# A change to a kernel

A Trainium2 kernel in raw Bass. Each change is traced through the code before it is run; then its result is given, and at the end why.

## The inputs

From the reference program:

~~~python
kernel_name = 'mk_flamingo_gated_d1_seqx_r4_4e5f4d'
~~~

The reference program's inputs, by name, type and shape:

~~~text
x: float32 [8, 256, 512]
ctx_2048: float32 [8, 256, 512]
mask_BxS2_bk0: bool [8, 256]
g_xattn: float32 [1]
g_ffn: float32 [1]
L0_ffn_w_router: float32 [8, 512]
L0_ffn_w_gate: float32 [8, 192, 512]
L0_ffn_w_up: float32 [8, 192, 512]
L0_ffn_w_down: float32 [8, 512, 192]
~~~

## The kernel

This version passes the check below. Parts that the changes do not touch are left out, as marked.

~~~python
import concourse.bass as bass
from concourse import mybir
from concourse.alu_op_type import AluOpType as ALU
from contextlib import ExitStack, nullcontext
B, S, D = 8, 256, 512
T = B * S
E, I = 8, 192
NTK = 16
NT = 39
NTP = 40
NF = 2 * T // 128
KC = 4
DW = 520
NB = 5
ROWS = T + 128 * NB
NU = 5 * E
NST = 8
SPLIT = [0, 1, 1, 3, 2, 3, 3, 2, 3, 3, 2, 3, 3, 3, 2, 3, 3]
EB = 4
NE = 4 * EB - 7
NEP = (NE + 3) // 4 * 4
NL = 32
NXT = 7
EPS = 1e-5
RB = 6
SIDES = [(2, 2, 5), (2, 2, 3), (1, 1, 2), (1, 1, 2), (2, 2, 2), (2, 2, 3), (1, 3, 4), (2, 1, 2)] + [(0, 0, 0)] * 31
AHEAD = 12
SCALE = float(D) ** -0.5
def flamingo(nc, x, ctxn, ctxt, mask, gates, wr, wgu, wd1, wd2, cst, cstb, out):
# ... lines 30 to 34 left out
    ACT = mybir.ActivationFunctionType
    AX = mybir.AxisListType
    x2s = nc.dram_tensor("x2s", [T, DW], fp32, kind="Internal").ap()
    ctx = ExitStack()
    with ctx:
        def sb(name, shape, dt=fp32, where=None):
            return (where or ctx).enter_context(nc.sbuf_tensor(name, shape, dt))
        def pb(name):
            return ctx.enter_context(nc.psum_tensor(name, [128, 512], fp32))
        def sem(name):
            return ctx.enter_context(nc.semaphore(name))
# ... lines 46 to 52 left out
        CS = sb("CS", [128, 525])
# ... lines 54 to 68 left out
        CB = sb("CB", [128, 272], bf16)
# ... lines 70 to 73 left out
        WR = sb("WR", [128, KC, E])
        rs1 = sb("rs1", [128, 16])
        rs2 = sb("rs2", [128, 16])
        nb1 = sb("nb1", [128, 16])
        nb2 = sb("nb2", [128, 16])
        mv1 = sb("mv1", [128, 16, 2])
        mv2 = sb("mv2", [128, 16, 2])
# ... lines 81 to 84 left out
        GB = sb("GB", [128, 10])
# ... lines 86 to 88 left out
        MS = sb("MS", [128, 8, 2, E], bf16)
        ERE = sb("ERE", [1, NEP], i32)
        ERL = sb("ERL", [1, NL], i32)
        IXE = sb("IXE", [128, NEP], i32)
        IXI = sb("IXI", [128, NL], i32)
        IXG = sb("IXG", [128, NL], i32)
        TF = sb("TF", [1, 30])
        TW = sb("TW", [1, 30])
        TE = sb("TE", [1, NE - 1])
        TV = sb("TV", [1, NE - 1])
        TNE = sb("TNE", [1, 1], i32)
        TN = sb("TN", [1, 2], i32)
        LN = sb("LN", [1, 1], i32)
        lnf = sb("lnf", [1, 1])
        Y2 = sb("Y2", [128, 2, D])
        Y2T = sb("Y2T", [128, KC, 128])
        WS = sb("WS", [128, 2, 512])
        TA = sb("TA", [128, 4, 128], f32r)
        TB = sb("TB", [128, 4, 128], f32r)
# ... lines 108 to 119 left out
        OH = sb("OH", [128, 2, 2, E])
# ... lines 121 to 128 left out
        sv = sb("sv", [128, 2])
        bad = sb("bad", [128, 1])
        jq = sb("jq", [128, 1])
        lql = sb("lql", [128, 1])
        inc = sb("inc", [128, E])
        sel = sb("sel", [128, NL])
        selE = sb("selE", [128, NL, E], bf16)
        eq8 = lte[:, 1, :]
        Tsb = sb("Tsb", [128, 128])
        zz = WS[:, 0, 0:NL]
        EJ = sb("EJ", [128, NTP, E])
        cj8 = sb("cj8", [128, 2, E])
        cj = sb("cj", [128, 4])
        a = ExitStack()
        X = sb("X", [128, NXT, D], where=a)
        CT = sb("CT", [128, 2, KC, S], where=a)
        CX = sb("CX", [128, 2, 2, D], where=a)
        XL = sb("XL", [128, D], where=a)
        XLT = sb("XLT", [128, 2, KC, 128], where=a)
        P = sb("P", [128, 2, S], where=a)
        PT = sb("PT", [128, 2, 2, 128], where=a)
        mbf = P[0:B, 0, :]
        a.close()
        b_ = ExitStack()
        NX = 6
        XG = sb("XG", [128, NX, DW], where=b_)
        sb("past_x", [128, NXT * D - NX * DW], where=b_)
        XTh = sb("XTh", [128, 2, KC, 128], f32r, where=b_)
        XTl = sb("XTl", [128, 2, KC, 128], f32r, where=b_)
        SG = sb("SG", [128, 2, I], where=b_)
        H = sb("H", [128, 2, 256], where=b_)
        HTh = sb("HTh", [128, 2, 2, 128], f32r, where=b_)
        HTl = sb("HTl", [128, 2, 2, 128], f32r, where=b_)
        sb("past_cx", [128, 128], where=b_)
        YT = sb("YT", [128, NB, D], where=b_)
        b_.close()
        A0, A1, S0, S1, PO, PL, PC, PTB = [pb(n) for n in ("A0", "A1", "S0", "S1", "PO", "PL", "PC", "PTB")]
        SC = [S0, S1]
        def xg(j):
            return (j + 2) % NX
        s_c = sem("s_c")
        s_m = sem("s_m")
        s_cb2 = sem("s_cb2")
        s_x = [sem(f"s_xb{i}") for i in range(NXT)]
        s_ct = [sem(f"s_ct{i}") for i in range(2)]
        s_cx = [sem(f"s_cx{i}") for i in range(2)]
        s_ws = [sem(f"s_ws{i}") for i in range(NST)]
        s_d = sem("s_d")
# ... lines 177 to 180 left out
        s_mb = sem("s_mb")
        s_st1 = sem("s_st1")
        s_rs1 = sem("s_rs1")
        s_xl = sem("s_xl")
        s_nb1 = sem("s_nb1")
# ... lines 186 to 194 left out
        s_x2 = sem("s_x2")
        s_st2 = sem("s_st2")
        s_rs2 = sem("s_rs2")
        s_y2 = sem("s_y2")
# ... lines 199 to 214 left out
        s_so = [sem(f"s_so{i}") for i in range(NXT)]
        s_sy = [sem(f"s_sy{i}") for i in range(2)]
# ... lines 217 to 248 left out
        s_y = sem("s_y")
        s_add = [sem(f"s_add{i}") for i in range(NB)]
        block = ctx.enter_context(nc.Block())
        def part(u):
            return u // 5, (u % 5 if u < NU - 5 else (u - 1) % 5)
        def wunit(u):
            e, n = part(u)
            if n < 3:
                c = slice(1536 * e + 512 * n, 1536 * e + 512 * n + 512)
                return wgu[3 * e + n], WGlf[:, c].bitcast(fp32), WGhf[:, c], WGlf[:, c]
            if n == 4:
                return wd2[e], WS[:, e % 2, :], WD2[:, e, :], WD2[64:128, e, :]
            return wd1[e], WD1l[:, e, :].bitcast(fp32), WD1h[:, e, :], WD1l[:, e, :]
        def units(s):
            return range(*[min(NU, sum(SPLIT[:max(0, n)])) for n in (s, s + 1)])
        STEPS = NTK + 9
        def tiles_of(eng):
            eng.wait_ge(s_ln, 1)
            return eng.value_load(LN[0:1, 0:1], min_val=NF, max_val=NT)
        def lives(eng, n, j):
            return eng.If(n > j) if j >= NF else nullcontext()
        @block.sync
        def _(sp):
            def loadx(k):
                if k >= NXT:
                    sp.wait_ge(s_so[k % NXT], 16 * (k // NXT))
                    sp.wait_ge(s_y2, k - NXT + 1)
                sp.dma_start(X[:, k % NXT, :], x[k // 2][:, k % 2, :]).then_inc(s_x[k % NXT], 16)
            def loadct(b):
                if b >= 2:
                    sp.wait_ge(s_sc, 2 * (b - 1))
                sp.dma_start(CT[:, b % 2, :, :], ctxt[b]).then_inc(s_ct[b % 2], 16)
            def loadcx(b):
                if b >= 2:
                    sp.wait_ge(s_pv, 2 * (b - 1))
                sp.dma_start(CX[:, b % 2, :, :], ctxn[b]).then_inc(s_cx[b % 2], 16)
            def rows(to, k):
                return to[k // 2 * S:(k // 2 + 1) * S, :].rearrange("(p i) d -> p i d", i=2)[:, k % 2, :]
            def loadw(u):
                if u >= NST:
                    sp.wait_ge(s_wh, u - NST + 1)
                if part(u)[1] == 4 and u >= 10:
                    sp.wait_ge(s_wl, 5 * part(u)[0] - 5)
                sp.dma_start(wunit(u)[1], wunit(u)[0]).then_inc(s_ws[u % NST], 16)
            loadx(0)
            sp.dma_start(CS[:, :], cst).then_inc(s_c, 16)
            sp.dma_start(mrow[:], mask).then_inc(s_m, 16)
            sp.dma_start(gr[:, :], gates).then_inc(s_m, 16)
            sp.dma_start(CB[:, :], cstb).then_inc(s_cb2, 16)
            loadx(1)
            loadct(0)
            loadcx(0)
            loadx(2)
            sp.dma_start(WR[:, :, :], wr).then_inc(s_cb2, 16)
            loadx(3)
            loadct(1)
            loadcx(1)
            for u in units(1):
                loadw(u)
            for k in range(4, NXT):
                loadx(k)
            for s in range(STEPS + 2):
                if s % 2 == 1 and 2 <= (s + 1) // 2 < B:
                    loadct((s + 1) // 2)
                if s % 2 == 0 and 2 <= s // 2 < B:
                    loadcx(s // 2)
                if NXT <= s + 3 < NTK:
                    loadx(s + 3)
                for u in units(s + 2):
                    loadw(u)
                k = s - 4
                if 0 <= k < NTK:
                    sp.wait_ge(s_y2, k + 1)
                    sp.dma_start(rows(x2s, k)[:, 0:D], Y2[:, k % 2, :]).then_inc(s_sy[k % 2], 16)
                k = s - 3
                if 0 <= k < NTK:
                    sp.wait_ge(s_x2, k + 1)
                    sp.dma_start(rows(out, k), X[:, k % NXT, :]).then_inc(s_so[k % NXT], 16)
                if s >= 9 and s % 2 == 1 and (s - 9) // 2 < B:
                    b = (s - 9) // 2
                    sp.wait_ge(s_cb, b + 1)
                    sp.dma_start(x2s[b * S:(b + 1) * S, D:DW].rearrange("(p i) d -> p i d", i=2),
                                 comb[:, 2 * b:2 * b + 2, :]).then_inc(s_scb[b >= EB], 16)
            live = tiles_of(sp)
            for i in range(NB):
                sp.wait_ge(s_add[i], 16 * ((NF + NB - 1 - i) // NB))
            for j in range(NF, NT):
                with lives(sp, live, j):
                    sp.wait_ge(s_add[j % NB], 16 * (j // NB + 1))
            for j in range(NT - NX, NT):
                with lives(sp, live, j - NX):
                    sp.wait_ge(s_g[j % NX], 16 * (j // NX + 1))
        @block.gpsimd
        def _(pool):
            pool.wait_ge(s_c, 16)
            last = [None]
            def settle():
                if last[0]:
                    pool.wait_ge(*last[0])
            def rstd(mv, k, rs, s_in, s_out):
                last[0] = (s_out, k + 1)
                pool.wait_ge(s_in, k + 1)
                pool.tensor_tensor(out=rs[:, k:k + 1], in0=mv[:, k, 1:2], in1=mhalf, op=ALU.pow).then_inc(s_out, 1)
            def lo(u):
                pool.wait_ge(s_wh, u + 1)
                _, raw, hi, low = wunit(u)
                half = part(u)[1] == 4
                p = slice(64, 128) if half else slice(0, 128)
                if half:
                    settle()
                pool.tensor_tensor(out=low, in0=raw[p], in1=hi[p].bitcast(fp32), op=ALU.subtract).then_inc(s_wl, 1)
                last[0] = (s_wl, u + 1)
                if half:
                    settle()
            def odds(b):
                pool.wait_ge(s_dd, b + 1)
                pool.wait_ge(s_cb, b)
                pool.tensor_tensor(out=e2[:, :, 0], in0=euler.to_broadcast([128, 2]), in1=dd[:, :, 0], op=ALU.pow)\
                    .then_inc(s_e2, 1)
            def gather(j):
                if j >= NX:
                    pool.wait_ge(s_tx, j - NX + 1)
                    pool.wait_ge(s_cj, j - NX + 1)
                rows, at = (x2s[0:EB * S, :], IXE[:, j:j + 1]) if j < NE else (x2s, IXG[:, j - NE:j - NE + 1])
                pool.indirect_dma_start(out=XG[:, xg(j), :], out_offset=None, in_=rows,
                                        in_offset=bass.IndirectOffsetOnAxis(ap=at, axis=0))\
                    .then_inc(s_g[j % NX], 16)
            def landed(n):
                for i in range(NB):
                    if (n + NB - 1 - i) // NB:
                        pool.wait_ge(s_add[i], 16 * ((n + NB - 1 - i) // NB))
            def stored(*tiles):
                pool.wait_ge(s_y2, max(tiles) + 1)
                for k in tiles:
                    pool.wait_ge(s_so[k % NXT], 16 * (k // NXT + 1))
            def fence(j):
                bits, i = (early, j - 1) if j < NE else (turns[(j - NE - 1) // 15], (j - NE - 1) % 15)
                with pool.If((bits & (1 << i)) != 0):
                    landed(j)
            rstd(mv1, 0, rs1, s_st1, s_rs1)
            rstd(mv1, 1, rs1, s_st1, s_rs1)
            for s in range(NTK + 3):
                for u in units(s - 1)[0:1]:
                    lo(u)
                if 0 <= s - 3 < NTK:
                    rstd(mv2, s - 3, rs2, s_st2, s_rs2)
                if s == NTK + 2:
                    odds(6)
                    stored(13)
                    gather(3)
                for u in units(s - 1)[1:]:
                    lo(u)
                if s + 2 < NTK:
                    rstd(mv1, s + 2, rs1, s_st1, s_rs1)
                if s == NTK:
                    pool.wait_ge(s_ixe, 1)
                    pool.wait_ge(s_sy[0], 16 * EB)
                    pool.wait_ge(s_sy[1], 16 * EB)
                    pool.wait_ge(s_scb[0], 16 * EB)
                    stored(9, 10)
                    gather(0)
                    stored(11)
                    gather(1)
                if s == NTK + 1:
                    stored(12)
                    gather(2)
            pool.wait_ge(s_tne, 1)
            early = pool.value_load(TNE[0:1, 0:1], min_val=0, max_val=(1 << 13) - 1)
            stored(14, 15)
            for j in range(4, NX):
                gather(j)
            live = None
            for j in range(NT):
                with lives(pool, live, j):
                    if j == 1:
                        odds(7)
                    pool.wait_ge(s_y, j + 1)
                    if j == NE:
                        landed(j)
                    elif j:
                        fence(j)
                    to = IXE[:, j:j + 1] if j < NE else IXI[:, j - NE:j - NE + 1]
                    pool.indirect_dma_start(out=out, out_offset=bass.IndirectOffsetOnAxis(ap=to, axis=0),
                                            in_=YT[:, j % NB, :], in_offset=None, compute_op=ALU.add)\
                        .then_inc(s_add[j % NB], 16)
                    if j + NX == NE:
                        pool.wait_ge(s_ixg, 1)
                        pool.wait_ge(s_sy[0], 16 * 8)
                        pool.wait_ge(s_sy[1], 16 * 8)
                        pool.wait_ge(s_scb[1], 16 * (B - EB))
                    if j + NX < NT:
                        gather(j + NX)
                    if j == NE - 1:
                        pool.wait_ge(s_tn, 1)
                        pool.wait_ge(s_ixi, 1)
                        turns = [pool.value_load(TN[0:1, g:g + 1], min_val=0, max_val=(1 << 15) - 1)
                                 for g in range(2)]
                        live = tiles_of(pool)
        @block.scalar
        def _(act):
            act.wait_ge(s_m, 32)
            act.activation(gt[:, :], gr[:, :], ACT.Tanh).then_inc(s_gt, 1)
            def ev1(k):
                act.wait_ge(s_t1, k + 1)
                if k >= 2:
                    act.wait_ge(s_sc, k - 1)
                act.activation(XLT[:, k % 2, :, :], A0[:, :].rearrange("p (k c) -> p k c", k=KC), ACT.Copy)\
                    .then_inc(s_xt, 1)
            def exp(k):
                act.wait_ge(s_mx, k + 1)
                if k >= 2:
                    act.wait_ge(s_tp, k - 1)
                act.activation(P[:, k % 2, :], SC[k % 2][:, 0:S], ACT.Exp, bias=nmx[:, k:k + 1], scale=SCALE,
                               accum_out=rsum[:, k:k + 1]).then_inc(s_ex, 1)
            def evp(k):
                act.wait_ge(s_tp, k + 1)
                if k >= 2:
                    act.wait_ge(s_pv, k - 1)
                act.activation(PT[:, k % 2, :, :], SC[k % 2][:, 256:512].rearrange("p (k c) -> p k c", k=2),
                               ACT.Copy).then_inc(s_pt, 1)
            def ev2(k):
                act.wait_ge(s_t2, k + 1)
                if k >= 1:
                    act.wait_ge(s_rt, k)
                act.activation(Y2T[:, :, :], A1[:, :].rearrange("p (k c) -> p k c", k=KC), ACT.Copy)\
                    .then_inc(s_y2t, 1)
            def xln(k):
                act.wait_ge(s_nb1, k + 1)
                if k:
                    act.wait_ge(s_t1, k)
                act.activation(XL[:, :], X[:, k % NXT, :], ACT.Identity, bias=nb1[:, k:k + 1],
                               scale=rs1[:, k:k + 1]).then_inc(s_xl, 1)
            def x2ln(k):
                act.wait_ge(s_nb2, k + 1)
                if k >= 2:
                    act.wait_ge(s_t2, k - 1)
                    act.wait_ge(s_sy[k % 2], 16 * (k // 2))
                act.activation(Y2[:, k % 2, :], X[:, k % NXT, :], ACT.Identity, bias=nb2[:, k:k + 1],
                               scale=rs2[:, k:k + 1]).then_inc(s_y2, 1)
            def hi(u):
                act.wait_ge(s_ws[u % NST], 16 * (u // NST + 1))
                act.activation(wunit(u)[2], wunit(u)[1], ACT.Copy).then_inc(s_wh, 1)
            def weigh(b):
                act.wait_ge(s_dd, b + 1)
                if b:
                    act.wait_ge(s_cb, b)
                act.activation(e2[:, :, :], dd[:, :, :], ACT.Exp).then_inc(s_e2, 1)
            def xhi(j):
                act.wait_ge(s_tx, j + 1)
                if j >= 2:
                    act.wait_ge(s_gu, j - 1)
                act.activation(XTh[:, j % 2, :, :], A0[:, :].rearrange("p (k c) -> p k c", k=KC),
                               ACT.Copy).then_inc(s_xh, 1)
            def silu(j):
                act.wait_ge(s_gu, j + 1)
                if j >= 2:
                    act.wait_ge(s_h, j - 1)
                act.activation(SG[:, j % 2, :], SC[j % 2][:, 0:I], ACT.Silu).then_inc(s_sg, 1)
            def hhi(j):
                act.wait_ge(s_th, j + 1)
                if j >= 2:
                    act.wait_ge(s_dn, j - 1)
                act.activation(HTh[:, j % 2, :, :], SC[j % 2][:, 0:256].rearrange("p (k c) -> p k c", k=2),
                               ACT.Copy).then_inc(s_hh, 1)
            def yev(j):
                act.wait_ge(s_dn, j + 1)
                act.wait_ge(s_cj, j + 1)
                if j >= NB:
                    act.wait_ge(s_add[j % NB], 16 * (j // NB))
                act.activation(YT[:, j % NB, :], PO[:, :], ACT.Copy, scale=cj[:, j % 4:j % 4 + 1])\
                    .then_inc(s_y, 1)
            xln(0)
            for s in range(NTK + 1):
                if 0 <= s - 4 < NTK:
                    ev2(s - 4)
                if s < NTK:
                    ev1(s)
                if s + 1 < NTK:
                    xln(s + 1)
                if 0 <= s - 2 < NTK:
                    evp(s - 2)
                if s >= 7 and s % 2 == 1 and (s - 7) // 2 < B:
                    weigh((s - 7) // 2)
                if 0 <= s - 3 < NTK:
                    x2ln(s - 3)
                if 0 <= s - 1 < NTK:
                    exp(s - 1)
                for u in units(s):
                    hi(u)
            ev2(13)
            evp(15)
            weigh(5)
            act.activation(rsum[:, 0:1], rinv[:, 0:1], ACT.Silu)
            xhi(0)
            x2ln(14)
            live = None
            for j in range(NT):
                with lives(act, live, j):
                    silu(j)
                    if j < 2:
                        ev2(14 + j)
                    if j == AHEAD:
                        live = tiles_of(act)
                    if j + 1 < NT:
                        xhi(j + 1)
                    if j == 0:
                        x2ln(15)
                    if j >= 1:
                        yev(j - 1)
                    hhi(j)
                    if j == 7:
                        act.wait_ge(s_ejp, 1)
                        act.wait_ge(s_er, 1)
                        act.activation(EJ[:, NE:NT, :],
                                       PL[:, 64:64 + (NT - NE) * E].rearrange("p (j e) -> p j e", e=E), ACT.Copy,
                                       scale=GB[:, 8:9]).then_inc(s_ej, 1)
            for j in range(NF, NT + 1):
                with act.If(live == j):
                    yev(j - 1)
        @block.vector
        def _(dve):
            chain = [0]
            def link(ins):
                chain[0] += 1
                ins.then_inc(s_d, 1)
                dve.wait_ge(s_d, chain[0])
# ... lines 575 to 583 left out
            def need(n):
                dve.wait_ge(s_d, n)
            def stats(src, mv, k, s_out):
# ... lines 587 to 591 left out
                need(n)
                dve.tensor_scalar(mv[:, k, 1:2], mv[:, k, 1:2], EPS, None, ALU.add).then_inc(s_out, 1)
                yield
            def st1(k):
                dve.wait_ge(s_x[k % NXT], 16 * (k // NXT + 1))
                yield from stats(X[:, k % NXT, :], mv1, k, s_st1)
            def nbias(mv, rs, nb, k, s_in, s_out):
                dve.wait_ge(s_in, k + 1)
                dve.tensor_scalar(nb[:, k:k + 1], mv[:, k, 0:1], rs[:, k:k + 1], -1.0, ALU.mult, ALU.mult)\
                    .then_inc(s_out, 1)
                yield
            def rowmax(k):
                dve.wait_ge(s_sc, k + 1)
                n = mark(dve.reduce_max(nmx[:, k:k + 1], SC[k % 2][:, 0:S], AX.X))
                yield
                need(n)
                dve.tensor_scalar(nmx[:, k:k + 1], nmx[:, k:k + 1], -SCALE, None, ALU.mult).then_inc(s_mx, 1)
                yield
            done = {}
            def norm(k):
                if k == 0:
                    dve.wait_ge(s_gb, 1)
                    dve.tensor_copy(GB[:, :], PC[:, 0:10]).then_inc(s_gbc, 1)
                    dve.wait_ge(s_gbc, 1)
                dve.wait_ge(s_ex, k + 1)
                n = mark(dve.reciprocal(rinv[:, k:k + 1], rsum[:, k:k + 1]))
                yield
                need(n)
                n = mark(dve.tensor_tensor(rinv[:, k:k + 1], rinv[:, k:k + 1], GB[:, k // 2:k // 2 + 1], ALU.mult))
                done[k] = n
                yield
            def x2(k):
                need(done[k])
                dve.wait_ge(s_pv, k + 1)
                xt = X[:, k % NXT, :]
                dve.scalar_tensor_tensor(out=xt, in0=PO[:, :], scalar=rinv[:, k:k + 1], in1=xt,
                                         op0=ALU.mult, op1=ALU.add).then_inc(s_x2, 1)
                yield
                dve.wait_ge(s_x2, k + 1)
                yield from stats(xt, mv2, k, s_st2)
            def top2(b):
                dve.wait_ge(s_rt, 2 * b + 2)
                for i in range(2):
                    n = mark(dve.max(out=mx[:, i, :], in_=PL[:, 8 * i:8 * i + 8]))
                    yield
                need(n)
                for i in range(2):
                    last = dve.max_index(out=ix[:, i, :], in_max=mx[:, i, :], in_values=PL[:, 8 * i:8 * i + 8])
                    if i == 0:
                        yield
                last.then_inc(s_lc, 1)
                yield
                if b:
                    dve.wait_ge(s_e2, b)
                dve.tensor_tensor(dd[:, :, :], mx[:, :, 1:2], mx[:, :, 0:1], ALU.subtract).then_inc(s_dd, 1)
                yield
            def ranks(b):
                dve.wait_ge(s_lc, b + 1)
                n = mark(dve.tensor_tensor(OH[:, :, :, :], io8,
                                           ix[:, :, 0:2].unsqueeze(3).to_broadcast([128, 2, 2, E]), ALU.is_equal))
                yield
                need(n)
                dve.tensor_tensor(MS[:, b, :, :], OH[:, :, 0, :], OH[:, :, 1, :], ALU.add).then_inc(s_ms, 1)
                yield
                if b >= RB:
                    return
                dve.wait_ge(s_ms, b + 1)
                dve.wait_ge(s_rn, b + 1)
                n = mark(dve.tensor_tensor(Rt[:, :], Rn[:, b, :], MS[:, b, 0, :], ALU.add))
                yield
                need(n)
                dve.tensor_tensor(Rn[:, b + 1, :], Rt[:, :], MS[:, b, 1, :], ALU.add).then_inc(s_rn, 1)
                yield
            def slots(b):
                dve.wait_ge(s_cum, b + 1)
                dve.tensor_tensor(pr[:, :, :, :], OH[:, :, :, :],
                                  PC[:, 0:16].rearrange("p (i e) -> p i e", i=2).unsqueeze(2)
                                  .to_broadcast([128, 2, 2, E]), ALU.mult).then_inc(s_cr, 1)
                yield
                dve.wait_ge(s_cr, b + 1)
                n = mark(dve.reduce_sum(sl[:, :, :], pr[:, :, :, :], AX.X))
                yield
                need(n)
                n = mark(dve.tensor_scalar(Qi[:, :, :], sl[:, :, :], 1.0 / 128, -0.49609375, ALU.mult, ALU.add))
                yield
                need(n)
                n = mark(dve.scalar_tensor_tensor(out=rr[:, :, :], in0=Qi[:, :, :], scalar=-128.0, in1=sl[:, :, :],
                                                  op0=ALU.mult, op1=ALU.add))
                yield
                if b:
                    dve.wait_ge(s_tab, b)
                dve.tensor_tensor(TA[:, :, :], io128.unsqueeze(1).to_broadcast([128, 4, 128]),
                                  Qi[:, :, :].rearrange("p i k -> p (i k)").unsqueeze(2).to_broadcast([128, 4, 128]),
                                  ALU.is_equal)
                yield
                need(n)
                for i in range(2):
                    for k in range(2):
                        dve.tensor_scalar(TB[:, 2 * i + k, :], io128, rr[:, i, k:k + 1],
                                          tv[:, 2 * b + i:2 * b + i + 1], ALU.is_equal, ALU.mult).then_inc(s_oh, 1)
                        yield
            def coefs(b):
                dve.wait_ge(s_e2, b + 1)
                n = mark(dve.tensor_scalar(den[:, :, :], e2[:, :, :], 1.0, None, ALU.add))
                yield
                need(n)
                n = mark(dve.reciprocal(cc[:, :, 0:1], den[:, :, :]))
                yield
                need(n)
                n = mark(dve.tensor_tensor(cc[:, :, 1:2], cc[:, :, 0:1], e2[:, :, :], ALU.mult))
                yield
                need(n)
                n = mark(dve.tensor_tensor(pc[:, :, :, :], OH[:, :, :, :],
                                           cc[:, :, :].unsqueeze(3).to_broadcast([128, 2, 2, E]), ALU.mult))
                yield
                need(n)
                dve.tensor_tensor(comb[:, 2 * b:2 * b + 2, :], pc[:, :, 0, :], pc[:, :, 1, :], ALU.add)\
                    .then_inc(s_cb, 1)
                yield
            def chosen(turn, counts, half, lqx, n):
                dve.tensor_scalar(nti[:, :], counts, 1.0 / 128, half, ALU.mult, ALU.add).then_inc(s_nti, 1)
                yield
                dve.wait_ge(s_nti, turn)
# ... lines 715 to 737 left out
            def braid(p, q):
                for _ in p:
                    next(q, None)
                    yield
                yield from q
            def queue(*parts):
                for p in parts:
                    yield from p
            side = []
            def weave(main, every):
                def step():
                    while side:
                        if next(side[0], side) is not side:
                            return
                        side.pop(0)
                wait = 0
                for _ in main:
                    for _ in range(wait):
                        step()
                    wait = 2 if every else 1
                while every > 1 and side:
                    step()
# ... lines 760 to 762 left out
            dve.wait_ge(s_m, 32)
            link(dve.tensor_scalar(mbf, mrow[:, :], 1e30, -1e30, ALU.mult, ALU.add))
            for _ in nbias(mv1, rs1, nb1, 0, s_rs1, s_nb1):
                pass
            link(dve.tensor_reduce(va[:, :], mrow[:, :], AX.X, ALU.max))
            dve.tensor_scalar(mb[0:B, :], mbf, va[:, 0:1], None, ALU.mult).then_inc(s_mb, 1)
            dve.wait_ge(s_gt, 1)
            link(dve.tensor_scalar(gv[:, 0:8], ident[0:B, 0:B], va[:, 0:1], gt[:, 0:1], ALU.mult, ALU.mult))
            dve.tensor_scalar(gv[:, 8:9], ident[0:B, 0:1], gt[:, 1:2], None, ALU.mult).then_inc(s_gv, 1)
            for _ in queue(st1(1), nbias(mv1, rs1, nb1, 1, s_rs1, s_nb1)):
                pass
            def table():
                dve.wait_ge(s_tab, EB)
                dve.tensor_copy(Tsb[:, :], PTB[:, 0:128]).then_inc(s_tsb, 1)
                yield
            def first_tiles():
                dve.wait_ge(s_ixpe, 1)
                dve.tensor_scalar(IXE[:, :], A0[:, 0:NEP], float(T), float(T - 1), ALU.add, ALU.min)\
                    .then_inc(s_ixe, 1)
                yield
                dve.tensor_copy(ERE[:, :], A0[0:1, 16:16 + NEP]).then_inc(s_ere, 1)
                yield
                ej = A0[:, 32:32 + NE * E]
                dve.tensor_scalar(EJ[:, 0:NE, :], ej.rearrange("p (j e) -> p j e", e=E), GB[:, 8:9], None, ALU.mult)\
                    .then_inc(s_eje, 1)
                yield
                dve.reduce_sum(inc[:, :], ej.rearrange("p (j e) -> p e j", e=E), AX.X).then_inc(s_inc, 1)
                yield
            def taken():
                dve.wait_ge(s_ere, 1)
                n = mark(dve.tensor_tensor(TE[:, :], ERE[:, 1:NE], ERE[:, 0:NE - 1], ALU.not_equal))
                yield
                need(n)
                n = mark(dve.tensor_tensor(TV[:, :], TE[:, :], bit[0:1, 0:NE - 1], ALU.mult))
                yield
                need(n)
# ... lines 799 to 821 left out
            def last_tiles():
                dve.wait_ge(s_tab, B)
                dve.tensor_tensor(Tsb[:, :], PTB[:, 0:128], Tsb[:, :], ALU.add).then_inc(s_tsb, 1)
                yield
                dve.wait_ge(s_ixp, 1)
                dve.tensor_scalar(IXG[:, :], PC[:, 0:NL], float(T), float(T - 1), ALU.add, ALU.min).then_inc(s_ixg, 1)
                yield
                n = mark(dve.scalar_tensor_tensor(out=zz, in0=PC[:, 0:NL], scalar=0.0, in1=padr[:, 0:NL],
# ... lines 830 to 832 left out
                dve.scalar_tensor_tensor(out=IXI[:, :], in0=PC[:, 0:NL], scalar=float(T), in1=zz,
                                         op0=ALU.add, op1=ALU.add).then_inc(s_ixi, 1)
                yield
                dve.wait_ge(s_ejp, 1)
                dve.tensor_copy(ERL[:, :], PL[0:1, 16:16 + NL]).then_inc(s_er, 1)
                yield
                n = mark(dve.reduce_sum(lnf[:, :], ntf[0:1, :], AX.X))
# ... lines 840 to 856 left out
            def whole():
                dve.wait_ge(s_cum, EB)
                yield from chosen(1, PC[:, 16:24], -0.49609375, lq, NE)
            def left():
# ... lines 861 to 877 left out
                                  SC[j % 2][:, 0:256].rearrange("p (k c) -> p k c", k=2),
                                  HTh[:, j % 2, :, :].bitcast(fp32), ALU.subtract).then_inc(s_hl, 1)
            def coef(j):
                if j >= 4:
                    dve.wait_ge(s_y, j - 3)
                link(dve.tensor_tensor(cj8[:, j % 2, :], XG[:, xg(j), D:DW], EJ[:, j, :], ALU.mult))
                dve.reduce_sum(cj[:, j % 4:j % 4 + 1], cj8[:, j % 2, :], AX.X).then_inc(s_cj, 1)
            for s in range(NTK + 1):
                main = []
                if 0 <= s - 3 < NTK:
                    main.append(x2(s - 3))
                if s == 2 * EB + 8:
                    main.append(table())
                if s + 2 < NTK:
                    main.append(st1(s + 2))
                if 0 <= s - 3 < NTK:
                    main.append(nbias(mv2, rs2, nb2, s - 3, s_rs2, s_nb2))
                if 0 <= s - 1 < NTK:
                    main.append(rowmax(s - 1))
                if s == 2 * EB + 8:
                    main.append(first_tiles())
                if s + 2 < NTK:
                    main.append(nbias(mv1, rs1, nb1, s + 2, s_rs1, s_nb1))
                if 0 <= s - 1 < NTK:
                    main.append(norm(s - 1))
                if s >= 6 and s % 2 == 0:
                    side.append(top2((s - 6) // 2))
                if s == 2 * EB + 6:
                    side.append(braid(slots(EB - 1), whole()))
                elif s >= 8 and s % 2 == 0:
                    side.append(slots((s - 8) // 2))
                if s >= 6 and s % 2 == 0:
                    side.append(ranks((s - 6) // 2))
                if s >= 7 and s % 2 == 1:
                    side.append(coefs((s - 7) // 2))
                weave(queue(*main), s >= NTK)
            def steps(n):
                for _ in range(n):
                    while side and next(side[0], side) is side:
                        side.pop(0)
            def first_xlo():
                xlo(0)
                yield
            side += [coefs(5), top2(6), taken()]
            weave(queue(x2(14), first_xlo(), nbias(mv2, rs2, nb2, 14, s_rs2, s_nb2), x2(15)), 2)
            side += [slots(5), ranks(6), coefs(6),
                     braid(slots(6), queue(top2(7), braid(ranks(7), coefs(7)))),
                     braid(slots(7), left()), last_tiles()]
            live = None
            for j in range(NT):
                with lives(dve, live, j):
                    mul(j)
# ... lines 930 to 935 left out
                    if j + 1 < NT:
                        xlo(j + 1)
                    dve.wait_ge(s_g[j % NX], 16 * (j // NX + 1))
                    if j == NE:
                        dve.wait_ge(s_ej, 1)
# ... lines 941 to 945 left out
        def _(pe):
            def warm(n, m=CB[:, 0:128]):
                for _ in range(n):
                    pe.matmul(S0[:, 0:128], m, m, start=True, stop=True)
# ... lines 950 to 956 left out
            def tp(k):
                pe.wait_ge(s_ex, k + 1)
                for c in range(2):
                    m = pe.transpose(SC[k % 2][:, 256 + 128 * c:384 + 128 * c],
                                     P[:, k % 2, 128 * c:128 * c + 128], ident)
                m.then_inc(s_tp, 1)
            def score(k):
                b = k // 2
                pe.wait_ge(s_xt, k + 1)
                pe.wait_ge(s_ct[b % 2], 16 * (b // 2 + 1))
                if k >= 2:
                    pe.wait_ge(s_pt, k - 1)
                pe.matmul(SC[k % 2][:, 0:S], idb[:, b:b + 1].to_broadcast([128, 128]), mb[:, :], start=True, stop=False)
                for c in range(KC):
                    m = pe.matmul(SC[k % 2][:, 0:S], XLT[:, k % 2, c, :], CT[:, b % 2, c, :],
                                  start=False, stop=(c == KC - 1))
                m.then_inc(s_sc, 1)
            def pv(k):
                b = k // 2
                pe.wait_ge(s_pt, k + 1)
                pe.wait_ge(s_cx[b % 2], 16 * (b // 2 + 1))
                if k:
                    pe.wait_ge(s_x2, k)
                for c in range(2):
                    m = pe.matmul(PO[:, :], PT[:, k % 2, c, :], CX[:, b % 2, c, :], start=(c == 0), stop=(c == 1))
                m.then_inc(s_pv, 1)
            def t2(k):
                pe.wait_ge(s_y2, k + 1)
                if k:
                    pe.wait_ge(s_y2t, k)
                for c in range(KC):
                    m = pe.transpose(A1[:, 128 * c:128 * c + 128], Y2[:, k % 2, 128 * c:128 * c + 128], ident)
                m.then_inc(s_t2, 1)
            def rt(k):
                pe.wait_ge(s_y2t, k + 1)
                b, i = k // 2, k % 2
                if i == 0 and b:
                    pe.wait_ge(s_lc, b)
                for c in range(KC):
                    m = pe.matmul(PL[:, 8 * i:8 * i + 8], Y2T[:, c, :], WR[:, c, :], start=(c == 0), stop=(c == KC - 1))
                m.then_inc(s_rt, 1)
            def cum(b):
                pe.wait_ge(s_ms, b + 1)
                if b:
                    pe.wait_ge(s_cr, b)
                else:
                    pe.wait_ge(s_gbc, 1)
                if b == EB - 1:
                    pe.wait_ge(s_rn, EB + 1)
                    pe.matmul(PC[:, 16:24], onesb, Rn[:, EB, :], start=True, stop=True)
                if b == EB:
                    pe.wait_ge(s_nti, 1)
                pe.wait_ge(s_rn, min(b, RB) + 1)
                for i in range(2):
                    o = PC[:, 8 * i:8 * i + 8]
                    pe.matmul(o, tri, MS[:, b, i, :], start=True, stop=False)
                    pe.matmul(o, onesb, ebr, start=False, stop=False)
                    for t in range(2 * RB, 2 * b) if b > RB else ():
                        pe.matmul(o, onesb, MS[:, t // 2, t % 2, :], start=False, stop=False)
                    if i:
                        pe.matmul(o, onesb, MS[:, b, 0, :], start=False, stop=False)
                    m = pe.matmul(o, onesb, Rn[:, min(b, RB), :], start=False, stop=True)
                m.then_inc(s_cum, 1)
            def tab(b):
                for n in range(4):
                    pe.wait_ge(s_oh, 4 * b + n + 1)
                    if b == EB and n == 0:
                        pe.wait_ge(s_tsb, 1)
                    m = pe.matmul(PTB[:, 0:128], TA[:, n, :], TB[:, n, :], start=(b in (0, EB) and n == 0),
                                  stop=(b in (EB - 1, B - 1) and n == 3))
                m.then_inc(s_tab, 1)
            zeros = MS[:, :, :, :].rearrange("p b i e -> p (b i e)")
            pe.wait_ge(s_ms0, 1)
            pe.wait_ge(s_c, 16)
            def first_list():
                pe.wait_ge(s_xt, NTK)
                pe.wait_ge(s_sel, 1)
                pe.wait_ge(s_tsb, 1)
                pe.matmul(A0[:, 0:NEP], Tsb[:, :], sel[:, 0:NEP], start=True, stop=True)
                pe.matmul(A0[0:1, 16:16 + NEP], eq, sel[:, 0:NEP], start=True, stop=True)
                pe.matmul(A0[:, 32:32 + NE * E], onesb, selE[:, 0:NE, :].rearrange("p j e -> p (j e)"),
                          start=True, stop=True).then_inc(s_ixpe, 1)
# ... lines 1039 to 1044 left out
            def last_list():
                pe.wait_ge(s_sel, 2)
                pe.matmul(PL[0:1, 16:16 + NL], eq, sel[:, :], start=True, stop=True)
                pe.matmul(PL[:, 64:64 + (NT - NE) * E], onesb,
                          selE[:, 0:NT - NE, :].rearrange("p j e -> p (j e)"), start=True, stop=True)\
                    .then_inc(s_ejp, 1)
            def last_rows():
                pe.wait_ge(s_cr, B)
                pe.wait_ge(s_tsb, 2)
                pe.matmul(PC[:, 0:NL], Tsb[:, :], sel[:, :], start=True, stop=True).then_inc(s_ixp, 1)
            for s in range(NTK):
                t1(s)
                if s == 0:
                    warm(20, zeros)
                if s >= 2:
                    tp(s - 2)
                if s == 1:
                    pe.wait_ge(s_cb2, 32)
                    pe.wait_ge(s_mb, 1)
                if s >= 1:
                    score(s - 1)
                if s == 1:
                    pe.wait_ge(s_gv, 1)
                    for h in range(2):
                        m = pe.matmul(PC[64 * h:64 * h + 64, 0:10], ones64[0:B, :], gv[:, :], start=True, stop=True)
                    m.then_inc(s_gb, 1)
                if s >= 4:
                    rt(s - 4)
                if s >= 2:
                    pv(s - 2)
                if s >= 3:
                    t2(s - 3)
                if s >= 7 and s % 2 == 1:
                    cum((s - 7) // 2)
                if s >= 9 and s % 2 == 1:
                    tab((s - 9) // 2)
            tp(14)
            score(15)
            first_list()
            pv(14)
            rt(12)
            t2(13)
            tp(15)
            def experts(j, numbers, i):
                found = nc.values_load_multi_w_load_instructions(
                    numbers[0:1, i:i + 4], engines=[mybir.EngineType.PE], min_val=0, max_val=E - 1,
                    skip_runtime_bounds_check_because="each is a column number below E, picked by a one-hot product")[1]
                return {j + i: found[i] for i in range(4)}
            def tx(j):
                pe.wait_ge(s_g[j % NX], 16 * (j // NX + 1))
                if j:
                    pe.wait_ge(s_xlo, j)
# ... lines 1097 to 1118 left out
            def down(j, e):
# ... lines 1120 to 1122 left out
                else:
                    pe.wait_ge(s_x2, NTK)
                pe.wait_ge(s_hh, j + 1)
                pe.matmul(o, HTh[:, j % 2, 0, :], WD1h[:, bass.ds(e, 1), :], start=True, stop=False)
# ... lines 1127 to 1185 left out
def _consts():
# ... lines 1187 to 1193 left out
    c[:, 272:304] = np.tile(np.arange(8), 4)[None, :]
# ... lines 1195 to 1206 left out
def kernel(**inputs):
# ... lines 1208 to 1237 left out
    for name, v in arrays.items():
        feed[f"in_{name}"] = v
        args.append(nc.dram_tensor(f"in_{name}", v.shape, mybir.dt.from_np(v.dtype), kind="ExternalInput").ap())
    args.append(nc.dram_tensor("out_0", (ROWS, D), mybir.dt.float32, kind="ExternalOutput").ap())
# ... lines 1242 to 1245 left out
~~~

## The check

Each version is built for the chip and then run in the instruction-level simulator with its race detector on. The run must end, and the outputs must be finite and agree with the reference within bounds. A version can fail by a data race, a semaphore race, a deadlock, NaN or inf, wrong values, a read of memory that it has not written, or a refusal by the build. The simulator fills memory that was never written with NaN and refuses most reads of bytes that still belong to an earlier tile.

## Change 1, to the kernel above

~~~diff
--- before.py
+++ after.py
@@ -11,11 +11,11 @@
 NF = 2 * T // 128
 KC = 4
 DW = 520
-NB = 5
+NB = 7
 ROWS = T + 128 * NB
 NU = 5 * E
 NST = 8
-SPLIT = [0, 1, 1, 3, 2, 3, 3, 2, 3, 3, 2, 3, 3, 3, 2, 3, 3]
+SPLIT = [0, 1, 2] + [3] * 12 + [1]
 EB = 4
 NE = 4 * EB - 7
 NEP = (NE + 3) // 4 * 4
@@ -135,7 +135,7 @@
         selE = sb("selE", [128, NL, E], bf16)
         eq8 = lte[:, 1, :]
         Tsb = sb("Tsb", [128, 128])
-        zz = WS[:, 0, 0:NL]
+        zz = Y2T[:, 0, 0:NL]
         EJ = sb("EJ", [128, NTP, E])
         cj8 = sb("cj8", [128, 2, E])
         cj = sb("cj", [128, 4])
@@ -160,10 +160,12 @@
         HTh = sb("HTh", [128, 2, 2, 128], f32r, where=b_)
         HTl = sb("HTl", [128, 2, 2, 128], f32r, where=b_)
         sb("past_cx", [128, 128], where=b_)
-        YT = sb("YT", [128, NB, D], where=b_)
+        YT = sb("YT", [128, 5, D], where=b_)
         b_.close()
         A0, A1, S0, S1, PO, PL, PC, PTB = [pb(n) for n in ("A0", "A1", "S0", "S1", "PO", "PL", "PC", "PTB")]
         SC = [S0, S1]
+        def yt(j):
+            return YT[:, j % NB, :] if j % NB < 5 else WS[:, j % NB - 5, :]
         def xg(j):
             return (j + 2) % NX
         s_c = sem("s_c")
@@ -261,6 +263,8 @@
             return wd1[e], WD1l[:, e, :].bitcast(fp32), WD1h[:, e, :], WD1l[:, e, :]
         def units(s):
             return range(*[min(NU, sum(SPLIT[:max(0, n)])) for n in (s, s + 1)])
+        def rows(to, k):
+            return to[k // 2 * S:(k // 2 + 1) * S, :].rearrange("(p i) d -> p i d", i=2)[:, k % 2, :]
         STEPS = NTK + 9
         def tiles_of(eng):
             eng.wait_ge(s_ln, 1)
@@ -282,8 +286,6 @@
                 if b >= 2:
                     sp.wait_ge(s_pv, 2 * (b - 1))
                 sp.dma_start(CX[:, b % 2, :, :], ctxn[b]).then_inc(s_cx[b % 2], 16)
-            def rows(to, k):
-                return to[k // 2 * S:(k // 2 + 1) * S, :].rearrange("(p i) d -> p i d", i=2)[:, k % 2, :]
             def loadw(u):
                 if u >= NST:
                     sp.wait_ge(s_wh, u - NST + 1)
@@ -316,14 +318,6 @@
                     loadx(s + 3)
                 for u in units(s + 2):
                     loadw(u)
-                k = s - 4
-                if 0 <= k < NTK:
-                    sp.wait_ge(s_y2, k + 1)
-                    sp.dma_start(rows(x2s, k)[:, 0:D], Y2[:, k % 2, :]).then_inc(s_sy[k % 2], 16)
-                k = s - 3
-                if 0 <= k < NTK:
-                    sp.wait_ge(s_x2, k + 1)
-                    sp.dma_start(rows(out, k), X[:, k % NXT, :]).then_inc(s_so[k % NXT], 16)
                 if s >= 9 and s % 2 == 1 and (s - 9) // 2 < B:
                     b = (s - 9) // 2
                     sp.wait_ge(s_cb, b + 1)
@@ -387,19 +381,9 @@
                     landed(j)
             rstd(mv1, 0, rs1, s_st1, s_rs1)
             rstd(mv1, 1, rs1, s_st1, s_rs1)
-            for s in range(NTK + 3):
+            for s in range(NTK + 1):
                 for u in units(s - 1)[0:1]:
                     lo(u)
-                if 0 <= s - 3 < NTK:
-                    rstd(mv2, s - 3, rs2, s_st2, s_rs2)
-                if s == NTK + 2:
-                    odds(6)
-                    stored(13)
-                    gather(3)
-                for u in units(s - 1)[1:]:
-                    lo(u)
-                if s + 2 < NTK:
-                    rstd(mv1, s + 2, rs1, s_st1, s_rs1)
                 if s == NTK:
                     pool.wait_ge(s_ixe, 1)
                     pool.wait_ge(s_sy[0], 16 * EB)
@@ -407,11 +391,21 @@
                     pool.wait_ge(s_scb[0], 16 * EB)
                     stored(9, 10)
                     gather(0)
-                    stored(11)
-                    gather(1)
-                if s == NTK + 1:
-                    stored(12)
-                    gather(2)
+                if 0 <= s - 3 < NTK:
+                    rstd(mv2, s - 3, rs2, s_st2, s_rs2)
+                for u in units(s - 1)[1:]:
+                    lo(u)
+                if s + 2 < NTK:
+                    rstd(mv1, s + 2, rs1, s_st1, s_rs1)
+            stored(11)
+            gather(1)
+            rstd(mv2, 14, rs2, s_st2, s_rs2)
+            stored(12)
+            gather(2)
+            rstd(mv2, 15, rs2, s_st2, s_rs2)
+            odds(6)
+            stored(13)
+            gather(3)
             pool.wait_ge(s_tne, 1)
             early = pool.value_load(TNE[0:1, 0:1], min_val=0, max_val=(1 << 13) - 1)
             stored(14, 15)
@@ -429,15 +423,18 @@
                         fence(j)
                     to = IXE[:, j:j + 1] if j < NE else IXI[:, j - NE:j - NE + 1]
                     pool.indirect_dma_start(out=out, out_offset=bass.IndirectOffsetOnAxis(ap=to, axis=0),
-                                            in_=YT[:, j % NB, :], in_offset=None, compute_op=ALU.add)\
+                                            in_=yt(j), in_offset=None, compute_op=ALU.add)\
                         .then_inc(s_add[j % NB], 16)
-                    if j + NX == NE:
+                    if j == 0:
+                        gather(NX)
+                        gather(NX + 1)
+                    if j + NX + 2 == NE:
                         pool.wait_ge(s_ixg, 1)
                         pool.wait_ge(s_sy[0], 16 * 8)
                         pool.wait_ge(s_sy[1], 16 * 8)
                         pool.wait_ge(s_scb[1], 16 * (B - EB))
-                    if j + NX < NT:
-                        gather(j + NX)
+                    if j + NX + 2 < NT:
+                        gather(j + NX + 2)
                     if j == NE - 1:
                         pool.wait_ge(s_tn, 1)
                         pool.wait_ge(s_ixi, 1)
@@ -446,6 +443,12 @@
                         live = tiles_of(pool)
         @block.scalar
         def _(act):
+            def store_y2(k):
+                act.wait_ge(s_y2, k + 1)
+                act.dma_start(rows(x2s, k)[:, 0:D], Y2[:, k % 2, :]).then_inc(s_sy[k % 2], 16)
+            def store_x2(k):
+                act.wait_ge(s_x2, k + 1)
+                act.dma_start(rows(out, k), X[:, k % NXT, :]).then_inc(s_so[k % NXT], 16)
             act.wait_ge(s_m, 32)
             act.activation(gt[:, :], gr[:, :], ACT.Tanh).then_inc(s_gt, 1)
             def ev1(k):
@@ -515,7 +518,7 @@
                 act.wait_ge(s_cj, j + 1)
                 if j >= NB:
                     act.wait_ge(s_add[j % NB], 16 * (j // NB))
-                act.activation(YT[:, j % NB, :], PO[:, :], ACT.Copy, scale=cj[:, j % 4:j % 4 + 1])\
+                act.activation(yt(j), PO[:, :], ACT.Copy, scale=cj[:, j % 4:j % 4 + 1])\
                     .then_inc(s_y, 1)
             xln(0)
             for s in range(NTK + 1):
@@ -525,6 +528,10 @@
                     ev1(s)
                 if s + 1 < NTK:
                     xln(s + 1)
+                if 0 <= s - 4:
+                    store_y2(s - 4)
+                if 0 <= s - 3:
+                    store_x2(s - 3)
                 if 0 <= s - 2 < NTK:
                     evp(s - 2)
                 if s >= 7 and s % 2 == 1 and (s - 7) // 2 < B:
@@ -536,23 +543,30 @@
                 for u in units(s):
                     hi(u)
             ev2(13)
+            store_y2(13)
+            xhi(0)
             evp(15)
             weigh(5)
             act.activation(rsum[:, 0:1], rinv[:, 0:1], ACT.Silu)
-            xhi(0)
+            store_x2(14)
             x2ln(14)
             live = None
             for j in range(NT):
                 with lives(act, live, j):
+                    if j == 0:
+                        store_y2(14)
                     silu(j)
                     if j < 2:
                         ev2(14 + j)
+                    if j == 0:
+                        store_x2(15)
                     if j == AHEAD:
                         live = tiles_of(act)
                     if j + 1 < NT:
                         xhi(j + 1)
                     if j == 0:
                         x2ln(15)
+                        store_y2(15)
                     if j >= 1:
                         yev(j - 1)
                     hhi(j)
@@ -775,11 +789,12 @@
                 dve.wait_ge(s_tab, EB)
                 dve.tensor_copy(Tsb[:, :], PTB[:, 0:128]).then_inc(s_tsb, 1)
                 yield
-            def first_tiles():
+            def first_rows():
                 dve.wait_ge(s_ixpe, 1)
                 dve.tensor_scalar(IXE[:, :], A0[:, 0:NEP], float(T), float(T - 1), ALU.add, ALU.min)\
                     .then_inc(s_ixe, 1)
                 yield
+            def first_experts():
                 dve.tensor_copy(ERE[:, :], A0[0:1, 16:16 + NEP]).then_inc(s_ere, 1)
                 yield
                 ej = A0[:, 32:32 + NE * E]
@@ -884,33 +899,35 @@
                 dve.reduce_sum(cj[:, j % 4:j % 4 + 1], cj8[:, j % 2, :], AX.X).then_inc(s_cj, 1)
             for s in range(NTK + 1):
                 main = []
+                if s == NTK:
+                    main.append(first_rows())
                 if 0 <= s - 3 < NTK:
                     main.append(x2(s - 3))
-                if s == 2 * EB + 8:
-                    main.append(table())
+                if s == NTK:
+                    main.append(first_experts())
                 if s + 2 < NTK:
                     main.append(st1(s + 2))
                 if 0 <= s - 3 < NTK:
                     main.append(nbias(mv2, rs2, nb2, s - 3, s_rs2, s_nb2))
+                if s == 2 * EB + 7:
+                    main.append(table())
                 if 0 <= s - 1 < NTK:
                     main.append(rowmax(s - 1))
-                if s == 2 * EB + 8:
-                    main.append(first_tiles())
                 if s + 2 < NTK:
                     main.append(nbias(mv1, rs1, nb1, s + 2, s_rs1, s_nb1))
                 if 0 <= s - 1 < NTK:
                     main.append(norm(s - 1))
                 if s >= 6 and s % 2 == 0:
                     side.append(top2((s - 6) // 2))
-                if s == 2 * EB + 6:
+                if s == 2 * EB + 5:
                     side.append(braid(slots(EB - 1), whole()))
-                elif s >= 8 and s % 2 == 0:
+                if s >= 8 and s % 2 == 0 and s != 2 * EB + 6:
                     side.append(slots((s - 8) // 2))
                 if s >= 6 and s % 2 == 0:
                     side.append(ranks((s - 6) // 2))
                 if s >= 7 and s % 2 == 1:
                     side.append(coefs((s - 7) // 2))
-                weave(queue(*main), s >= NTK)
+                weave(queue(*main), s >= 2 * EB + 5)
             def steps(n):
                 for _ in range(n):
                     while side and next(side[0], side) is side:
@@ -1063,6 +1080,8 @@
                     pe.wait_ge(s_mb, 1)
                 if s >= 1:
                     score(s - 1)
+                if s == 2 * EB + 5:
+                    cum(EB - 1)
                 if s == 1:
                     pe.wait_ge(s_gv, 1)
                     for h in range(2):
@@ -1074,13 +1093,15 @@
                     pv(s - 2)
                 if s >= 3:
                     t2(s - 3)
-                if s >= 7 and s % 2 == 1:
+                if s >= 7 and s % 2 == 1 and s != 2 * EB + 5:
                     cum((s - 7) // 2)
-                if s >= 9 and s % 2 == 1:
+                if s >= 9 and s % 2 == 1 and s != 2 * EB + 7:
                     tab((s - 9) // 2)
+                if s == 2 * EB + 6:
+                    tab(EB - 1)
             tp(14)
+            first_list()
             score(15)
-            first_list()
             pv(14)
             rt(12)
             t2(13)
~~~

### Trace

1. Hunks in order.
- `NB` 5 to 7: more `s_add` semaphores, larger `ROWS`, all `% NB` counts. `SPLIT` reshaped: unit schedule for `loadw`, `hi`, `lo`.
- `zz` moves from `WS` to `Y2T[:, 0, 0:NL]`.
- `YT` fixed at 5 slots; `yt(j)` maps slots 5, 6 onto `WS[:, 0]`, `WS[:, 1]`.
- `rows` hoisted; the Y2 and X stores leave `sp`, with their `s_y2`, `s_x2` waits.
- Pool prologue reordered: `gather(0)` before `rstd(mv2, 13)`, gathers 1 to 3 between `rstd` 14 and 15.
- Pool tile loop: scatter reads `yt(j)`; `gather(NX)`, `gather(NX + 1)` at j = 0; lookahead becomes `j + NX + 2`; the `s_ixg` wait moves to `j + NX + 2 == NE`.
- ACT: `store_y2`, `store_x2` added (`s_sy`, `s_so`); `yev` writes `yt(j)`; `xhi(0)` moves before `evp(15)`.
- DVE: `first_tiles` split; `table()` at s = 15; the braid of `slots(3)` and `whole()` at s = 13; `weave` flag from s = 13.
- PE: `cum(3)` earlier in s = 13, `tab(3)` at s = 14, `first_list()` before `score(15)`.

2. `SPLIT`: 0 + 1 + 2 + 36 + 1 = 40 = `NU`, in 16 entries. `units(15)` is unit 39, `units(16)` is empty. Pool runs `units(s - 1)` for s up to 16, so `lo(39)` is still issued. All 40 units pass through `loadw`, `hi` and `lo`.

3. The gather ring. `NX` stays 6, `XG` has 6 slots, `xg(j) = (j + 2) % 6`. For j >= 6, `gather` waits `pool.wait_ge(s_tx, j - NX + 1)` and `pool.wait_ge(s_cj, j - NX + 1)`. These keep the slot safe, but they block the pool queue.
- j = 0: scatter 0, `gather(6)` needs `s_cj >= 1`, `gather(7)` needs `s_cj >= 2`, then `0 + 6 + 2 = 8 < 39` gives `gather(8)` with `s_cj >= 3`.
- j = 1: `odds(7)` first, then scatter 1; `1 + 8 == NE` (NE = 9), so the `s_ixg` wait, then `gather(9)` with `s_cj >= 4`.
- General j: `gather(j + 8)` needs `s_tx >= j + 3` and `s_cj >= j + 3`, that is `coef(j + 2)`. The last is j = 30, `gather(38)`.
Each gather 0 to 38 is issued once.

4. Does `coef(j + 2)` depend on something pool issues later? It waits `dve.wait_ge(s_y, j - 3)` for its own index, here `s_y >= j - 1`, and `s_g` of tile j + 2, gathered long before. `yev(j + 1)` waits `s_add` of tile j - 6, already issued. In steady state there is no cycle.

5. The early trips carry side work. `coefs(7)` waits `dve.wait_ge(s_e2, b + 1)`, so `s_e2 >= 8`. ACT gives six increments (`weigh` 0 to 4 at s = 7 to 15, then `weigh(5)`), `odds(6)` the seventh, `odds(7)` the eighth. `odds(7)` sits at the top of pool's j = 1, now behind `gather(8)`, which needs `coef(2)` issued on DVE. The question is whether DVE reaches the first step of `coefs(7)` before `coef(2)`.

6. Step counts of the side list, from the printed `yield`s: `slots(5)` 8, `ranks(6)` 2 (returns at `b >= RB`), `coefs(6)` 5, together 15. `SIDES` rows sum to 9, 7, 4, 4, 6, 7, 8, 5, cumulative 9, 16, 20, 24, 30, 37, 45, 50. The `steps` calls that consume `SIDES` are in left-out lines; the totals are read as per-trip budgets. In `braid(slots(6), queue(top2(7), braid(ranks(7), coefs(7))))` step 16 is braid step 1. `top2(7)` yields 5 times (2 maxes, one after the first `max_index`, one after `s_lc`, one after `s_dd`), so braid steps 1 to 5 are side steps 16 to 20. Braid step 6, side step 21, runs the first step of `ranks(7)` and the first of `coefs(7)`. That falls in DVE trip 3, after the 20 steps of trips 0 to 2.

7. Where `coef(2)` is issued is left out. The printed `dve.wait_ge(s_g[j % NX], 16 * (j // NX + 1))` and the `s_ej` wait at `j == NE` in trip j guard exactly what `coef(j)` reads (`XG[:, xg(j), D:DW]`, `EJ[:, j, :]`), which places `coef(j)` in trip j. Then `coef(2)` precedes side step 21, and `odds(7)` is released. `odds(7)` needs `s_dd >= 8` (step 20) and `s_cb >= 7` (step 15), both earlier. This suspicion closes by one trip of margin.

8. The `s_ixg` wait, now at pool j = 1 instead of j = 3. `s_ixg` comes from step 2 of `last_tiles()`. After the first braid (8 steps of `slots(6)` cover `top2(7)` and 3 more, 2 remain: steps 16 to 25) comes `braid(slots(7), left())`, at least 8 steps, up to step 33 or later; `left` is left out. So `s_ixg` is raised no earlier than step 35, in DVE trip 5 or later. The total budget is 50, with trips 6 and 7 holding steps 38 to 50. While pool waits, scatters 0, 1 and gathers 0 to 8 are issued. DVE trip j needs `s_g` for j and, through `xlo(j + 1)` and `tx(j + 1)`, for j + 1: trip 7 needs gather 8, which is out. `coef(7)` needs `s_y >= 4`. ACT `yev(j)` waits on `s_add` only for `j >= NB`: `yev(7)` needs scatter 0, `yev(8)` scatter 1, both issued. With seven `yt` slots, ACT, PE and DVE can run through trip 7 without pool. No cycle forms.

9. `s_sy` and `s_scb` at that wait: `store_y2` runs for k = 0 to 12 in the loop, then 13, 14, 15, giving 128 on each `s_sy`. `store_x2` covers 0 to 13, 14, 15. `s_scb[1]` needs `coefs(7)`, after `odds(7)`, issued before the wait.

10. Stores on ACT. `store_y2(k)` waits `s_y2 >= k + 1` from `x2ln(k)`, one trip earlier; `x2ln(k + 2)` waits `s_sy`. `store_x2(s - 3)` waits for DVE `x2(s - 3)`, which needs `pv(s - 3)` and `evp(s - 3)` from trip s - 1. `store_x2(14)` follows `evp(14)`; `store_x2(15)` needs `pv(15)`, after `evp(15)`. One DMA per `s_so` slot is in flight, since `loadx` waits for the earlier store.

11. `xhi(0)` before `evp(15)`: `tx(0)` needs `gather(0)`, which needs `s_ixe`, `stored(9, 10)`, `s_sy` at 64 and `s_scb[0]` at 64. `s_ixe` comes from `first_rows` at the head of DVE s = 16, needing `first_list`: `s_xt >= 16`, `s_sel`, `s_tsb >= 1` from `table()` at s = 15 after `tab(3)` at PE s = 14. `tab(3)` needs `slots(3)`, drained from s = 13 with `every` true. None of these needs `evp(15)`. The position of `pv(15)` against `tx(0)` is left out. `tx(0)` overwriting A0 after `first_experts` is ordered in left-out lines.

12. `WS` as slots 5, 6: shape `[128, 512]` fp32 matches D. The last readers are `hi` and `lo` of the n = 4 units; `yev(5)` follows `s_dn >= 6`, and the weight waits of the expert matmuls are left out. The last `lo` precedes `gather(1)` on pool with `settle()`, and tile 5 lies downstream of that gather.

13. `zz` in `Y2T`: last reader `rt(15)`; `top2(7)` waits `s_rt >= 16` before `last_tiles`, on the same DVE queue. `ev2(15)` precedes `rt(15)` through `s_y2t`. Ordered.

14. `cum(3)` early: its `s_ms`, `s_cr`, `s_rn` waits travel with it. `ranks(3)` is queued at s = 12; `slots(3)` reads `OH` before `ranks(4)` by side order. `padr` against the larger `ROWS` is left out; a larger output only adds room.

15. Weighing. No fault follows from the printed lines. The thinnest points are the pool waits of steps 7 and 8, where a deadlock would be the failure; they close on the `SIDES` counts and on `if j >= NB` in `yev` with seven slots. The riskiest new access is `yt(5)` on `WS`, closed by the `s_wl` settle ahead of the gathers. The forecast is a pass.

Verdict before the run: it passes the check (chance of passing: 57 in 100).

### Result

The version deadlocked.

~~~text
DeadlockException: Deadlock detected!
simulate(): machine quiescent with 19 timeline(s) still parked — deadlock:
  core 0 I-1678: parked on SemWait { wait: SyncWait { sync_type: semaphore, id: 132, ant_name: Some("s_nb2"), wait_mode: sem_ge_imm, wait_value: Some(11), wait_reg: None }, receive_overhead_ns: 4 }
  core 0 I-204: parked on SemWait { wait: SyncWait { sync_type: semaphore, id: 156, ant_name: Some("s_cb"), wait_mode: sem_ge_imm, wait_value: Some(4), wait_reg: None }, receive_overhead_ns: 0 }
  core 0 I-2909: parked on SemWait { wait: SyncWait { sync_type: semaphore, id: 158, ant_name: Some("s_tab"), wait_mode: sem_ge_imm, wait_value: Some(3), wait_reg: None }, receive_overhead_ns: 7 }
  core 0 I-410: parked on SemWait { wait: SyncWait { sync_type: semaphore, id: 159, ant_name: Some("s_wh"), wait_mode: sem_ge_imm, wait_value: Some(34), wait_reg: None }, receive_overhead_ns: 35 }
[cut]
~~~

## Trying a fix

Of the four printed lines (the message is cut), `s_tab` at 3 fits `slots(3)` on DVE, `s_nb2` at 11 fits `x2ln(10)` on ACT, `s_wh` at 34 `lo(33)` on pool, and `s_cb` at 4 likely the `comb` store for b = 3. The change queues `slots(3)` at DVE s = 13 and weaves two side steps per main step, so its `s_tab` wait can come before `nbias(mv2, rs2, nb2, 10, ...)`. On PE, `tab(2)` stands after `t2(10)` in s = 13. That makes a ring: `slots(3)` waits for `tab(2)`, behind `t2(10)`, which needs `x2ln(10)`, which needs the `nbias` behind `slots(3)`. Step 14 moved `cum(3)` but missed this second wait. A repair can issue `tab(2)` before `t2(10)`. Directly after `cum(3)` suits: its `s_rn >= 5` comes from `ranks(3)`, queued behind `slots(2)`, so `s_oh` is then 12. `slots(4)` needs `tab(3)`, already issued at s = 14.

~~~diff
--- before.py
+++ after.py
@@ -1083,4 +1083,5 @@
                 if s == 2 * EB + 5:
                     cum(EB - 1)
+                    tab(EB - 2)
                 if s == 1:
                     pe.wait_ge(s_gv, 1)
@@ -1096,5 +1097,5 @@
                 if s >= 7 and s % 2 == 1 and s != 2 * EB + 5:
                     cum((s - 7) // 2)
-                if s >= 9 and s % 2 == 1 and s != 2 * EB + 7:
+                if s >= 9 and s % 2 == 1 and s not in (2 * EB + 5, 2 * EB + 7):
                     tab((s - 9) // 2)
                 if s == 2 * EB + 6:
~~~

`tab(2)` then runs before `rt(9)`, `pv(11)` and `t2(10)`, and needs nothing beyond what `cum(3)` awaited, so DVE gets past `slots(3)` and reaches `nbias` 10. The order of `tab` 0, 1, 2, 3 and the count of `s_tab` stay. `coefs(3)` next needs `weigh(3)`, which ACT issues before `x2ln(10)`. The remaining risk is a later fault that this one hid: the tail's gathers, the `WS` slots of `yt`, or a wait in the left-out part of `chosen`. Chance of passing: 77 in 100.

The patched version passed the check.

The run confirms that issuing `tab(2)` directly after `cum(3)` removes the ring, and that none of the later faults which the forecast feared shows in this check; the patched version was not run on a chip. The fault is cured and the whole change is kept. Only `rt(9)`, `pv(11)` and `t2(10)` now stand behind `tab(2)`, which asks for nothing that `cum(3)` had not awaited.

## Why change 1 failed

The rule comes from the code: a wait blocks everything after it in that engine's program order. In the original kernel the braid was queued at s = 14, after trip 13's `nbias`, so `tab(2)` in PE trip 13 could always be reached. A chip would hang too: the Trainium skill, "Debugging Trainium Hangs", names unsatisfiable semaphore waits as a cause of hangs.

The trace in hindsight. No step traced the waits inside `slots(3)` at its new place. Of `slots(3)`, step 14 checked only `OH`. Step 11 said "`tab(3)` needs `slots(3)`, drained from s = 13 with `every` true", assuming it completes. That is false: in trip 13 `slots(3)` stops at its `s_tab` wait, which the step leaves out. Nor does the closing `while` of `weave` drain the list, since `every > 1` fails for `True`; only the two side steps per main step run.

Step 15's "No fault follows from the printed lines" is false too. With three yields in `stats` (likely; partly left out), trip 12 queues 18 side steps and runs 12. The `s_tab` wait is then side step 6 + 5 = 11 of the 12 issued before `nbias` in trip 13.

Step 1 misplaced two gathers: `gather(1)` stands before `rstd` 14 and `gather(3)` after `rstd` 15; only `gather(2)` is between them. Step 6 miscounted `slots`: 9 yields, not 8. `coefs(7)` starts at side step 22, still in trip 3, step 7's steps 20 and 15 become 21 and 16, and step 8's `s_ixg` comes at step 37 or later. The pool waits of steps 7 and 8 stand unchanged in the patched version, which passed.

To carry over. When a side generator is queued a trip earlier or interleaved faster, list every wait inside it. Follow each producer through the other engines' program order to see whether it needs a main instruction that is now issued behind that wait.
